# A change to a kernel

A Trainium2 kernel in Tile for eight cores. Each change is traced through the code before it is run; then its result is given, and at the end why.

## The inputs

From the reference program:

~~~python
kernel_name = 'mk_xattn_ffn_d1_seqx_r8_8928dd'
~~~

The reference program's inputs, by name, type and shape, before any split over the cores:

~~~text
x: bfloat16 [32, 128, 128]
ctx_2048: bfloat16 [32, 128, 256]
mask_BxS2_fk1: bfloat16 [32, 128]
L0_xattn_W_src: bfloat16 [256, 256]
L0_xattn_b_src: bfloat16 [256]
L0_xattn_W_tgt: bfloat16 [128, 128]
L0_xattn_b_tgt: bfloat16 [128]
L0_xattn_W_out: bfloat16 [128, 256]
L0_xattn_b_out: bfloat16 [128]
L0_ffn_gate_w: bfloat16 [8, 128]
L0_ffn_gate_b: bfloat16 [8]
L0_ffn_w0: bfloat16 [8, 256, 128]
L0_ffn_b0: bfloat16 [8, 256]
L0_ffn_w1: bfloat16 [8, 256, 128]
L0_ffn_b1: bfloat16 [8, 256]
L0_ffn_w2: bfloat16 [8, 128, 256]
L0_ffn_b2: bfloat16 [8, 128]
~~~

## The kernel

This version passes the check below.

~~~python
import contextlib
import concourse.bass as bass
import concourse.tile as tile
from concourse import mybir
from concourse.libnrt import (
    PhysicalAddress,
    get_dma_mask_from_physical,
    logical_to_physical_core_id,
)
from concourse.masks import make_identity
BF16 = mybir.dt.bfloat16
F16 = mybir.dt.float16
F32 = mybir.dt.float32
ACT = mybir.ActivationFunctionType
ALU = mybir.AluOpType
AX = mybir.AxisListType
CORES = ("core_a", "core_b", "hbm")
SHIFT = 3.0
NE = 8
WARM = 10
def input_shard_spec():
    return {
        "x": (CORES, None, None),
        "ctx_2048": (CORES, None, None),
        "mask_BxS2_fk1": (CORES, None),
        "L0_ffn_w0": (CORES, None, None),
        "L0_ffn_w1": (CORES, None, None),
        "L0_ffn_w2": (CORES, None, None),
        "L0_ffn_b0": (CORES, None),
        "L0_ffn_b1": (CORES, None),
    }
def kernel(tc, ins, outs):
    nc = tc.nc
    pe, dve, act, pool, sp = nc.tensor, nc.vector, nc.scalar, nc.gpsimd, nc.sync
    out = outs[0]
    x, ctxd, mask = ins["x"], ins["ctx_2048"], ins["mask_BxS2_fk1"]
    st = contextlib.ExitStack()
    with st:
        cst = st.enter_context(tc.sbuf_pool(name="cst", bufs=1))
        sb = st.enter_context(tc.sbuf_pool(name="sb", bufs=1))
        ps = st.enter_context(tc.psum_pool(name="ps", bufs=3))
        pss = st.enter_context(tc.psum_pool(name="pss", bufs=1))
        st.enter_context(tc.manual_schedule())
        def psum(shape, dt=F32, name="pt"):
            return ps.tile(shape, dt, name=name, tag="pt")
        def bank(tag, shape, dt=F32):
            return pss.tile(shape, dt, name=tag, tag=tag)
        xs = sb.tile([128, 2, 2, 128], BF16, name="xs")
        ctx = sb.tile([128, 4, 256], BF16, name="ctx")
        wtgt = sb.tile([128, 128], BF16, name="wtgt")
        wsrc = sb.tile([128, 2, 256], BF16, name="wsrc")
        mskr = sb.tile([128, 512], BF16, name="mskr")
        mskb = mskr[:].rearrange("c (a o p j) -> c a o j p", a=2, o=1, j=2)
        bqp = sb.tile([1, 8, 32], BF16, name="bqp")
        w1n = sb.tile([128, 2, 128], BF16, name="w1n")
        w0n = sb.tile([128, 2, 128], BF16, name="w0n")
        w2n = sb.tile([128, 256], BF16, name="w2n")
        b1c = sb.tile([128, 2], BF16, name="b1c")
        b0c = sb.tile([128, 2], BF16, name="b0c")
        wout = sb.tile([128, 256], BF16, name="wout")
        bvc = sb.tile([128, 1], BF16, name="bvc")
        boutr = sb.tile([1, 128], BF16, name="boutr")
        gbb = sb.tile([128, 8], BF16, name="gbb")
        gws = sb.tile([8, 128], BF16, name="gws")
        b2s = sb.tile([8, 128], BF16, name="b2s")
        idf = cst.tile([128, 128], F32, name="idf")
        ones = cst.tile([128, 128], BF16, name="ones")
        shf = cst.tile([128, 1], F32, name="shf")
        mhalf = cst.tile([128, 4], F32, name="mhalf")
        sel = cst.tile([128, 2, 4, 32], BF16, name="sel")
        x2f = sb.tile([128, 2, 256], F16, name="x2f")
        scr = sb.tile([128, 2], F32, name="scr")
        sp.dma_start(out=xs[:].rearrange("p a j d -> p a (j d)"),
                     in_=x[:, :, :].rearrange("b t d -> (b t) d").rearrange("(a p j) d -> p a (j d)", a=2, j=2))
        act.dma_start(out=ctx[:], in_=ctxd[:, :, :].rearrange("b s i -> s b i"))
        make_identity(nc, idf[:])
        dve.memset(ones[:], 1.0)
        dve.memset(shf[:], -SHIFT)
        dve.memset(mhalf[:], -0.5)
        dve.memset(sel[:], 0.0)
        dve.memset(bqp[:], 0.0)
        pd = bank("pacc", [128, 512])
        for i in range(WARM):
            pe.matmul(pd[:], lhsT=ones[:], rhs=ones[:].rearrange("p (o n) -> p o n", o=1).to_broadcast([128, 4, 128]), start=True, stop=True)
        sp.dma_start(out=wsrc[:], in_=ins["L0_xattn_W_src"][:, :].rearrange("(c o) i -> o c i", c=2))
        sp.dma_start(out=wtgt[:], in_=ins["L0_xattn_W_tgt"][:, :])
        mflat = mask[:, :].rearrange("b t -> (b t)")
        sp.dma_start(out=mskr[:], in_=mflat.rearrange("(o n) -> o n", o=1).to_broadcast([128, 512]))
        with nc.allow_non_contiguous_dma(reason="small vectors"):
            sp.dma_start(out=bqp[:, :, 0:16], in_=ins["L0_xattn_b_tgt"][:].rearrange("(o h i) -> o h i", o=1, h=8))
            sp.dma_start(out=w1n[:], in_=ins["L0_ffn_w1"][0, :, :].rearrange("(p c) d -> p c d", c=2))
            sp.dma_start(out=w0n[:], in_=ins["L0_ffn_w0"][0, :, :].rearrange("(p c) d -> p c d", c=2))
            sp.dma_start(out=w2n[:], in_=ins["L0_ffn_w2"][0, :, :])
            pool.dma_start(out=b1c[:], in_=ins["L0_ffn_b1"][0, :].rearrange("(p c) -> p c", c=2))
            pool.dma_start(out=b0c[:], in_=ins["L0_ffn_b0"][0, :].rearrange("(p c) -> p c", c=2))
            sp.dma_start(out=wout[:], in_=ins["L0_xattn_W_out"][:, :])
            pool.dma_start(out=bvc[:], in_=ins["L0_xattn_b_src"][128:256].rearrange("(o c) -> o c", c=1))
            sp.dma_start(out=boutr[:], in_=ins["L0_xattn_b_out"][:].rearrange("(o c) -> o c", o=1))
            sp.dma_start(out=gws[:], in_=ins["L0_ffn_gate_w"][:, :])
            sp.dma_start(out=gbb[:], in_=ins["L0_ffn_gate_b"][:].rearrange("(o c) -> o c", o=1).to_broadcast([128, 8]))
            sp.dma_start(out=b2s[:], in_=ins["L0_ffn_b2"][:, :])
        act.activation(scr[:, 0:1], shf[:], ACT.Exp)
        dve.tensor_copy(sel[:, :, :, 0:16], idf[:].rearrange("p (g h i) -> p g h i", g=2, h=4))
        idb = cst.tile([128, 128], BF16, name="idb")
        dve.tensor_copy(idb[:], idf[:])
        idh = cst.tile([128, 128], F16, name="idh")
        dve.tensor_copy(idh[:], idf[:])
        idh2 = cst.tile([128, 128], F16, name="idh2")
        dve.tensor_scalar(out=idh2[:], in0=idf[:], scalar1=0.5, scalar2=None, op0=ALU.mult)
        dve.memset(x2f[:], 1.0)
        def selw(g):
            return sel[:, g].rearrange("p h i -> p (h i)")
        mvs, rs = {}, {}
        def stats(src, pref):
            bs = sb.tile([128, 2, 6], F32, name=pref + "bs")
            mv = mvs[pref] = sb.tile([128, 2, 2], F32, name=pref + "mv")
            for j in range(2):
                dve.bn_stats(bs[:, j, :], src[:, j, :])
            for j in range(2):
                dve.bn_aggr(mv[:, j, :], bs[:, j, :])
            ve = sb.tile([128, 2], F32, name=pref + "ve")
            dve.tensor_scalar(out=ve[:], in0=mv[:, :, 1], scalar1=1e-5, scalar2=None, op0=ALU.add)
            r = rs[pref] = sb.tile([128, 2], F32, name=pref + "r")
            pool.tensor_tensor(out=r[:], in0=ve[:], in1=mhalf[:, 0:2], op=ALU.pow)
        def normalize(eng, src, dst, pref):
            for j in range(2):
                eng.tensor_scalar(out=dst[:, j, :], in0=src[:, j, :], scalar1=mvs[pref][:, j, 0:1], scalar2=rs[pref][:, j:j + 1], op0=ALU.subtract, op1=ALU.mult)
        xn = sb.tile([128, 2, 2, 128], F32, name="xn")
        xh = sb.tile([128, 2, 2, 128], F16, name="xh")
        xl = sb.tile([128, 2, 2, 128], F16, name="xl")
        qT = sb.tile([128, 2, 2, 2, 128], F16, name="qT")
        kT = sb.tile([128, 2, 2, 2, 128], F16, name="kT")
        ctxT = sb.tile([128, 2, 2, 256], BF16, name="ctxT")
        wqT = sb.tile([128, 2, 128], BF16, name="wqT")
        wkT = sb.tile([128, 2, 2, 128], BF16, name="wkT")
        et = sb.tile([128, 2, 4, 2, 2, 128], F16, name="et")
        pxts, pscs = {}, {}
        def ctx_half(a, eng):
            pct = psum([128, 2, 2, 128], BF16)
            for ic in range(2):
                for b in range(2):
                    pe.transpose(pct[:, ic, b, :], ctx[:, 2 * a + b, ic * 128:(ic + 1) * 128], idb[:])
            eng(ctxT[:, a], pct[:].rearrange("p c b s -> p c (b s)"))
        def xt_half(a, eng):
            pxt = pxts[a] = bank(f"psc{2 + a}", [128, 2, 128])
            for j in range(2):
                pe.transpose(pxt[:, j, :], xn[:, a, j, :], idf[:])
            eng(xh[:, a], pxt[:])
        def xl_half(a):
            dve.tensor_tensor(out=xl[:, a], in0=pxts[a][:], in1=xh[:, a], op=ALU.subtract)
        def q_half(a):
            pq = psum([128, 2, 2, 128])
            for g in range(2):
                pe.matmul(pq[:, g], lhsT=wqT[:, g, :], rhs=xh[:, a], start=True, stop=False)
                pe.matmul(pq[:, g], lhsT=bqp[0:1, 4 * g:4 * g + 4, :].rearrange("o h i -> o (h i)"),
                          rhs=ones[0:1, :].rearrange("p (o n) -> p o n", o=1).to_broadcast([1, 2, 128]), start=False, stop=True)
            dve.tensor_tensor(out=qT[:, a], in0=pq[:], in1=mskb[:, a].to_broadcast([128, 2, 2, 128]), op=ALU.mult)
        def k_half(a, eng):
            pk = psum([128, 2, 256])
            for g in range(2):
                for ic in range(2):
                    pe.matmul(pk[:, g, :], lhsT=wkT[:, ic, g, :], rhs=ctxT[:, a, ic, :], start=ic == 0, stop=ic == 1)
            eng(kT[:, a].rearrange("p g b s -> p g (b s)"), pk[:])
        def score_half(a):
            psc = pscs[a] = [bank(f"psc{h}", [128, 2, 2, 128]) for h in range(4)]
            for b in range(2):
                for g in range(2):
                    for h in range(4):
                        pe.matmul(psc[h][:, b, g, :].rearrange("p (j t) -> p j t", j=2),
                                  lhsT=kT[32 * h:32 * h + 32, a, g, b, :],
                                  rhs=qT[32 * h:32 * h + 32, a, g, :, 64 * b:64 * b + 64],
                                  start=True, stop=True, skip_group_check=True)
        def exp_half(a):
            for h in range(4):
                act.activation(et[:, a, h].rearrange("p b g t -> p (b g t)"), pscs[a][h][:].rearrange("p b g t -> p (b g t)"), ACT.Exp, bias=shf[:, 0:1], scale=0.25)
        stats(xs[:, 0], "l10")
        stats(xs[:, 1], "l11")
        normalize(dve, xs[:, 0], xn[:, 0], "l10")
        normalize(pool, xs[:, 1], xn[:, 1], "l11")
        ctx_half(0, dve.tensor_copy)
        pwk = psum([128, 2, 2, 128])
        for ic in range(2):
            for g in range(2):
                pe.matmul(pwk[:, ic, g, :], lhsT=wsrc[:, 0, ic * 128:(ic + 1) * 128], rhs=selw(g), start=True, stop=True)
        act.copy(wkT[:], pwk[:])
        pwq = psum([128, 2, 128])
        for g in range(2):
            pe.matmul(pwq[:, g, :], lhsT=wtgt[:], rhs=selw(g), start=True, stop=True)
        act.copy(wqT[:], pwq[:])
        xt_half(0, act.copy)
        k_half(0, act.copy)
        q_half(0)
        xl_half(0)
        ctx_half(1, dve.tensor_copy)
        score_half(0)
        exp_half(0)
        xt_half(1, dve.tensor_copy)
        k_half(1, dve.tensor_copy)
        q_half(1)
        xl_half(1)
        w1p = sb.tile([128, 2, 128], F16, name="w1p")
        w0p = sb.tile([128, 2, 128], F16, name="w0p")
        for wp, wn, bc in ((w1p, w1n, b1c), (w0p, w0n, b0c)):
            for c in range(2):
                pool.tensor_tensor(out=wp[:, c, :], in0=wn[:, c, :], in1=wn[:, c, 127:128].to_broadcast([128, 128]), op=ALU.subtract)
            pool.tensor_copy(wp[:, :, 127], bc[:])
        mine = sb.tile([128, 6, 128], F16, name="mine")
        pw2 = psum([128, 2, 128], BF16)
        for c in range(2):
            pe.transpose(pw2[:, c, :], w2n[:].rearrange("p (h c) -> p c h", c=2)[:, c, :], idb[:])
        dve.tensor_copy(mine[:, 4:6], pw2[:])
        pw = psum([128, 4, 128], F16)
        for c in range(2):
            pe.transpose(pw[:, c, :], w1p[:, c, :], idh[:])
        for c in range(2):
            pe.transpose(pw[:, 2 + c, :], w0p[:, c, :], idh[:])
        dve.tensor_copy(mine[:, 0:4], pw[:])
        score_half(1)
        exp_half(1)
        act.activation(scr[:, 1:2], shf[:], ACT.Silu)
        pwt = psum([128, 2, 128], BF16)
        for ic in range(2):
            pe.transpose(pwt[:, ic, :], wsrc[:, 1, ic * 128:(ic + 1) * 128], idb[:])
        wvT = sb.tile([128, 2, 128], BF16, name="wvT")
        dve.tensor_copy(wvT[:], pwt[:])
        pcv = bank("pacc", [128, 136])
        for b in range(4):
            pe.matmul(pcv[:, 128 + b:129 + b], lhsT=mskr[0:1, b * 128:(b + 1) * 128], rhs=ones[0:1, 0:1], start=True, stop=True, skip_group_check=True)
        ind = sb.tile([128, 4], F32, name="ind")
        dve.tensor_scalar(out=ind[:], in0=pcv[:, 128:132], scalar1=0.0, scalar2=None, op0=ALU.not_equal)
        va = sb.tile([128, 4, 8, 17], F16, name="va")
        pool.tensor_copy(va[:, :, :, 16], ind[:].rearrange("p (b h) -> p b h", h=1).to_broadcast([128, 4, 8]))
        bvb = sb.tile([128, 128], BF16, name="bvb")
        pool.tensor_copy(bvb[:], bvc[:, 0:1].to_broadcast([128, 128]))
        pv = psum([128, 4, 128])
        for b in range(4):
            for ic in range(2):
                pe.matmul(pv[:, b, :], lhsT=ctxT[:, b // 2, ic, 128 * (b % 2):128 * (b % 2) + 128], rhs=wvT[:, ic, :], start=ic == 0, stop=ic == 1)
        dve.tensor_tensor(out=va[:, :, :, 0:16], in0=pv[:].rearrange("p b (h i) -> p b h i", h=8),
                          in1=ind[:].rearrange("p (b h i) -> p b h i", h=1, i=1).to_broadcast([128, 4, 8, 16]), op=ALU.mult)
        wall = sb.tile([128, 8, 6, 128], F16, name="wall")
        with tc.collective(replica_groups=[list(range(8))], shared_outs=[wall[:]], sems=1) as cc:
            inc = cc.remote_dma_broadcast_einops(wall[:].rearrange("p r c d -> p r (c d)"), mine[:].rearrange("p c d -> p (c d)"), remote_sem=cc.sems[0], repeat="R p f -> S p R f")
            cc.wait_inc(cc.sems[0], inc, acquire=[wall[:]])
        pwt2 = psum([128, 3, 128], BF16)
        for ic in range(2):
            pe.transpose(pwt2[:, ic, :], wout[:, ic * 128:(ic + 1) * 128], idb[:])
        pe.transpose(pwt2[:, 2, 0:8], gws[:], idb[0:8, 0:8])
        woT = sb.tile([128, 2, 128], BF16, name="woT")
        dve.tensor_copy(woT[:], pwt2[:, 0:2, :])
        gwT = sb.tile([128, 8], F32, name="gwT")
        dve.tensor_copy(gwT[:], pwt2[:, 2, 0:8])
        woF = sb.tile([128, 128], F32, name="woF")
        pool.tensor_copy(woF[:], woT[:, 1, :])
        pe.matmul(pcv[:, 0:128], lhsT=bvb[:], rhs=woT[:, 1, :], start=True, stop=False, skip_group_check=True)
        pe.matmul(pcv[:, 0:128], lhsT=ones[0:1, :], rhs=boutr[:], start=False, stop=True, skip_group_check=True)
        cv = sb.tile([128, 128], F32, name="cv")
        dve.tensor_copy(cv[:], pcv[:, 0:128])
        xb = sb.tile([128, 2, 2, 128], F32, name="xb")
        for a in range(2):
            pool.tensor_tensor(out=xb[:, a], in0=xs[:, a], in1=cv[:].rearrange("p (j d) -> p j d", j=1).to_broadcast([128, 2, 128]), op=ALU.add)
        rd = sb.tile([128, 2, 2, 8], F32, name="rd")
        u = sb.tile([128, 2, 2, 128], F32, name="u")
        uT = sb.tile([128, 2, 2, 128], F32, name="uT")
        x1 = sb.tile([128, 2, 2, 128], F32, name="x1")
        n2 = sb.tile([128, 2, 2, 128], F32, name="n2")
        x2T = sb.tile([128, 2, 2, 128], F32, name="x2T")
        gT = sb.tile([8, 2, 2, 128], F16, name="gT")
        gb = sb.tile([128, 2, 8, 256], F16, name="gb")
        xg = sb.tile([128, 2, 8, 256], F16, name="xg")
        lgs, tops, ges, ths, ggs = {}, {}, {}, {}, {}
        def av_half(a):
            pu = bank("pacc", [128, 2, 8, 17])
            for b in range(2):
                for g in range(2):
                    for h in range(4):
                        pe.matmul(pu[:, b, g * 4 + h, :], lhsT=et[:, a, h, b, g, :], rhs=va[:, 2 * a + b, g * 4 + h, :], start=True, stop=True, skip_group_check=True)
            dve.reciprocal(rd[:, a], pu[:, :, :, 16])
            dve.tensor_tensor(out=u[:, a].rearrange("p b (h i) -> p (b h) i", h=8),
                              in0=pu[:, :, :, 0:16].rearrange("p b h i -> p (b h) i"),
                              in1=rd[:, a].rearrange("p b (h i) -> p (b h) i", i=1).to_broadcast([128, 16, 16]), op=ALU.mult)
        def proj_half(a):
            po = psum([128, 2, 128])
            for j in range(2):
                pe.matmul(po[:, j, :], lhsT=xh[:, a, j, :], rhs=woT[:, 0, :], start=j == 0, stop=False, skip_group_check=True)
                pe.matmul(po[:, j, :], lhsT=xl[:, a, j, :], rhs=woT[:, 0, :], start=False, stop=False, skip_group_check=True)
            put = psum([128, 2, 128])
            for b in range(2):
                pe.transpose(put[:, b, :], u[:, a, b, :], idf[:])
            act.copy(uT[:, a].rearrange("c j (b p) -> c b j p", b=2), put[:].rearrange("c b (j p) -> c b j p", j=2))
            for j in range(2):
                pe.matmul(po[:, j, :], lhsT=uT[:, a, j, :], rhs=woF[:], start=False, stop=True, skip_group_check=True)
            dve.tensor_tensor(out=x1[:, a], in0=po[:], in1=xb[:, a], op=ALU.add)
        def trans_half(a):
            pnt = psum([128, 2, 128])
            for j in range(2):
                pe.transpose(pnt[:, j, :], n2[:, a, j, :], idf[:])
            act.copy(x2T[:, a], pnt[:])
            dve.tensor_copy(x2f[0:127, a].rearrange("c (j p) -> c j p", j=2), pnt[0:127])
        def gate_half(a):
            pl = psum([128, 2, 8])
            for j in range(2):
                pe.matmul(pl[:, j, :], lhsT=x2T[:, a, j, :], rhs=gwT[:], start=True, stop=True)
            lg = sb.tile([128, 2, 8], F32, name=f"lg{a}")
            dve.tensor_tensor(out=lg[:], in0=pl[:], in1=gbb[:].rearrange("p (j e) -> p j e", j=1).to_broadcast([128, 2, 8]), op=ALU.add)
            top = sb.tile([128, 2, 8], F32, name=f"top{a}")
            for j in range(2):
                dve.max(top[:, j, :], lg[:, j, :])
            s12 = sb.tile([128, 2, 1], F32, name=f"s12{a}")
            dve.tensor_tensor(out=s12[:], in0=top[:, :, 0:1], in1=top[:, :, 1:2], op=ALU.add)
            ce = sb.tile([128, 2, 8], F32, name=f"ce{a}")
            dve.scalar_tensor_tensor(out=ce[:], in0=s12[:].to_broadcast([128, 2, 8]), scalar=-0.5, in1=lg[:], op0=ALU.mult, op1=ALU.add)
            th = ths[a] = sb.tile([128, 2, 8], F32, name=f"th{a}")
            act.activation(th[:], ce[:], ACT.Tanh)
            ge = ges[a] = sb.tile([128, 2, 8], F32, name=f"ge{a}")
            dve.tensor_tensor(out=ge[:], in0=lg[:], in1=top[:, :, 1:2].to_broadcast([128, 2, 8]), op=ALU.is_ge)
        def gate2_half(a):
            gg = ggs[a] = sb.tile([128, 2, 8], F16, name=f"gg{a}")
            dve.scalar_tensor_tensor(out=gg[:], in0=ths[a][:], scalar=1.0, in1=ges[a][:], op0=ALU.add, op1=ALU.mult)
        def spread(a, ep, eng):
            gg = ggs[a]
            pg = bank(f"psc{2 + ep % 2}", [128, 2, 2, 128]) if a == 0 else psum([128, 2, 2, 128])
            for i in range(2):
                for j in range(2):
                    pe.matmul(pg[:, i, j, :], lhsT=gg[:, j, 2 * ep + i:2 * ep + i + 1].to_broadcast([128, 128]), rhs=idh2[:], start=True, stop=True)
            act.copy(gb[:, a, 2 * ep:2 * ep + 2].rearrange("p e (j n) -> p e j n", j=2), pg[:])
            eng.tensor_tensor(
                out=xg[:, a, 2 * ep:2 * ep + 2], in0=gb[:, a, 2 * ep:2 * ep + 2],
                in1=x2f[:, a].rearrange("c (e n) -> c e n", e=1).to_broadcast([128, 2, 256]), op=ALU.mult)
        def gtrans(a):
            pgt = psum([8, 2, 128], F16)
            for j in range(2):
                pe.transpose(pgt[:, j, :], ggs[a][:, j, :], idh[:])
            dve.tensor_scalar(out=gT[:, a], in0=pgt[:], scalar1=0.5, scalar2=None, op0=ALU.mult)
        y = sb.tile([128, 2, 2, 128], BF16, name="y")
        sl = sb.tile([128, 2, 8, 512], F16, name="sl")
        ag = sb.tile([128, 2, 8, 2, 256], F16, name="ag")
        paccs = {}
        def up(a, e):
            p1 = bank(f"psc{e % 2}", [128, 512])
            for c in range(2):
                pe.matmul(p1[:, c * 256:(c + 1) * 256], lhsT=wall[:, e, c, :], rhs=x2f[:, a], start=True, stop=True)
            act.activation(sl[:, a, e, :], p1[:], ACT.Silu)
        def gated(a, e, tag=None):
            p0 = bank(tag or f"psc{2 + e % 2}", [128, 512])
            for c in range(2):
                pe.matmul(p0[:, c * 256:(c + 1) * 256], lhsT=wall[:, e, 2 + c, :], rhs=xg[:, a, e, :], start=True, stop=True)
            dve.tensor_tensor(out=ag[:, a, e].rearrange("p c n -> p (c n)"), in0=p0[:], in1=sl[:, a, e, :], op=ALU.mult)
        def down(a, e):
            if e == 0:
                paccs[a] = bank("pacc", [128, 2, 128])
            for c in range(2):
                for j in range(2):
                    pe.matmul(paccs[a][:, j, :], lhsT=ag[:, a, e, c, j * 128:(j + 1) * 128], rhs=wall[:, e, 4 + c, :], start=e == 0 and c == 0 and j == 0, stop=False, skip_group_check=True)
        def finish_half(a):
            for j in range(2):
                pe.matmul(paccs[a][:, j, :], lhsT=gT[:, a, j, :], rhs=b2s[:], start=False, stop=True, skip_group_check=True)
            dve.tensor_tensor(out=y[:, a], in0=paccs[a][:], in1=x1[:, a], op=ALU.add)
        av_half(0)
        proj_half(0)
        stats(x1[:, 0], "l20")
        av_half(1)
        normalize(dve, x1[:, 0], n2[:, 0], "l20")
        proj_half(1)
        trans_half(0)
        stats(x1[:, 1], "l21")
        up(0, 0)
        up(0, 1)
        gate_half(0)
        up(0, 2)
        gate2_half(0)
        up(0, 3)
        normalize(dve, x1[:, 1], n2[:, 1], "l21")
        spread(0, 0, dve)
        trans_half(1)
        up(0, 4)
        spread(0, 1, pool)
        gate_half(1)
        gated(0, 0)
        gate2_half(1)
        up(0, 5)
        spread(0, 2, pool)
        gated(0, 1)
        down(0, 0)
        up(0, 6)
        spread(0, 3, pool)
        up(0, 7)
        gtrans(0)
        for e in range(2, 8):
            gated(0, e)
            down(0, e - 1)
            up(1, e - 2)
            if e < 6:
                spread(1, e - 2, pool)
        gtrans(1)
        up(1, 6)
        gated(1, 0)
        down(0, 7)
        finish_half(0)
        up(1, 7)
        for e in range(1, 8):
            gated(1, e)
            down(1, e - 1)
        down(1, 7)
        finish_half(1)
        every = sb.tile([128, 8, 2, 256], BF16, name="every")
        orow = out[:, :, :].rearrange("b t d -> (b t) d").rearrange("(r a p j) d -> p r a (j d)", r=8, a=2, j=2)
        with tc.collective(replica_groups=[list(range(8))], shared_outs=[every[:]], sems=2) as cc:
            for arm in tc.SwitchCoreId([mybir.EngineType.Pool, mybir.EngineType.SP], n=256):
                rank = arm.logical % 8
                p0id = logical_to_physical_core_id(arm.logical - rank, arm.node_id_4, trn_type="TRN2")
                pa = PhysicalAddress.from_phys(p0id, node_id=arm.node_id_4)
                m = get_dma_mask_from_physical(int(arm) % 128, p0id)
                if rank:
                    for a in range(2):
                        cc.remote_dma(every[:, rank, a, :], y[:, a].rearrange("p j d -> p (j d)"), remote_sem=cc.sems[a], pid=pa.pnc, routing_id=pa.rid, dma_engine_mask=m)
                else:
                    tot = 0
                    for r in range(1, 8):
                        pr = logical_to_physical_core_id(arm.logical + r, arm.node_id_4, trn_type="TRN2")
                        tot += bin(get_dma_mask_from_physical(pr, p0id)).count("1")
                    cc.wait_entry_barrier(synchronizes=[every[:]])
                    for a in range(2):
                        cc.wait_inc(cc.sems[a], tot, acquire=[every[:, :, a, :]])
                    for a in range(2):
                        sp.dma_start(out=orow[:, 0, a, :], in_=y[:, a].rearrange("p j d -> p (j d)"))
                        sp.dma_start(out=orow[:, 1:8, a, :], in_=every[:, 1:8, a, :])
~~~

## The check

Each version is built for the chip and then run in the instruction-level simulator with its race detector on. The run must end, and the outputs must be finite and agree with the reference within bounds. A version can fail by a data race, a semaphore race, a deadlock, NaN or inf, wrong values, a read of memory that it has not written, or a refusal by the build. The simulator fills memory that was never written with NaN and refuses most reads of bytes that still belong to an earlier tile. Tile gives a tile its slot at its first write; tiles of one tag take their slots in the order in which the code first writes them, while other ready work may be reordered; a deadlock over slots is found when the kernel is built.

## Change 1, to the kernel above

~~~diff
--- before.py
+++ after.py
@@ -17,7 +17,7 @@
 CORES = ("core_a", "core_b", "hbm")
 SHIFT = 3.0
 NE = 8
-WARM = 10
+WARM = 7
 def input_shard_spec():
     return {
         "x": (CORES, None, None),
@@ -45,13 +45,17 @@
             return ps.tile(shape, dt, name=name, tag="pt")
         def bank(tag, shape, dt=F32):
             return pss.tile(shape, dt, name=tag, tag=tag)
+        misc = bank("misc", [128, 512])
+        def warm(n):
+            for _ in range(n):
+                pe.matmul(misc[:, 272:512], lhsT=ones[:], rhs=ones2[:, 0:240], start=False, stop=False, skip_group_check=True)
         xs = sb.tile([128, 2, 2, 128], BF16, name="xs")
         ctx = sb.tile([128, 4, 256], BF16, name="ctx")
         wtgt = sb.tile([128, 128], BF16, name="wtgt")
         wsrc = sb.tile([128, 2, 256], BF16, name="wsrc")
         mskr = sb.tile([128, 512], BF16, name="mskr")
         mskb = mskr[:].rearrange("c (a o p j) -> c a o j p", a=2, o=1, j=2)
-        bqp = sb.tile([1, 8, 32], BF16, name="bqp")
+        bqp = sb.tile([128, 8, 32], BF16, name="bqp")
         w1n = sb.tile([128, 2, 128], BF16, name="w1n")
         w0n = sb.tile([128, 2, 128], BF16, name="w0n")
         w2n = sb.tile([128, 256], BF16, name="w2n")
@@ -59,12 +63,13 @@
         b0c = sb.tile([128, 2], BF16, name="b0c")
         wout = sb.tile([128, 256], BF16, name="wout")
         bvc = sb.tile([128, 1], BF16, name="bvc")
-        boutr = sb.tile([1, 128], BF16, name="boutr")
+        boutr = sb.tile([128, 128], BF16, name="boutr")
         gbb = sb.tile([128, 8], BF16, name="gbb")
         gws = sb.tile([8, 128], BF16, name="gws")
         b2s = sb.tile([8, 128], BF16, name="b2s")
         idf = cst.tile([128, 128], F32, name="idf")
         ones = cst.tile([128, 128], BF16, name="ones")
+        ones2 = cst.tile([128, 512], BF16, name="ones2")
         shf = cst.tile([128, 1], F32, name="shf")
         mhalf = cst.tile([128, 4], F32, name="mhalf")
         sel = cst.tile([128, 2, 4, 32], BF16, name="sel")
@@ -74,20 +79,21 @@
                      in_=x[:, :, :].rearrange("b t d -> (b t) d").rearrange("(a p j) d -> p a (j d)", a=2, j=2))
         act.dma_start(out=ctx[:], in_=ctxd[:, :, :].rearrange("b s i -> s b i"))
         make_identity(nc, idf[:])
+        dve.memset(ones2[:], 1.0)
         dve.memset(ones[:], 1.0)
         dve.memset(shf[:], -SHIFT)
         dve.memset(mhalf[:], -0.5)
         dve.memset(sel[:], 0.0)
         dve.memset(bqp[:], 0.0)
-        pd = bank("pacc", [128, 512])
+        dve.memset(boutr[:], 0.0)
         for i in range(WARM):
-            pe.matmul(pd[:], lhsT=ones[:], rhs=ones[:].rearrange("p (o n) -> p o n", o=1).to_broadcast([128, 4, 128]), start=True, stop=True)
+            pe.matmul(misc[:], lhsT=ones2[:, 0:128], rhs=ones2[:], start=True, stop=True)
         sp.dma_start(out=wsrc[:], in_=ins["L0_xattn_W_src"][:, :].rearrange("(c o) i -> o c i", c=2))
         sp.dma_start(out=wtgt[:], in_=ins["L0_xattn_W_tgt"][:, :])
         mflat = mask[:, :].rearrange("b t -> (b t)")
         sp.dma_start(out=mskr[:], in_=mflat.rearrange("(o n) -> o n", o=1).to_broadcast([128, 512]))
         with nc.allow_non_contiguous_dma(reason="small vectors"):
-            sp.dma_start(out=bqp[:, :, 0:16], in_=ins["L0_xattn_b_tgt"][:].rearrange("(o h i) -> o h i", o=1, h=8))
+            sp.dma_start(out=bqp[0:1, :, 0:16], in_=ins["L0_xattn_b_tgt"][:].rearrange("(o h i) -> o h i", o=1, h=8))
             sp.dma_start(out=w1n[:], in_=ins["L0_ffn_w1"][0, :, :].rearrange("(p c) d -> p c d", c=2))
             sp.dma_start(out=w0n[:], in_=ins["L0_ffn_w0"][0, :, :].rearrange("(p c) d -> p c d", c=2))
             sp.dma_start(out=w2n[:], in_=ins["L0_ffn_w2"][0, :, :])
@@ -95,7 +101,7 @@
             pool.dma_start(out=b0c[:], in_=ins["L0_ffn_b0"][0, :].rearrange("(p c) -> p c", c=2))
             sp.dma_start(out=wout[:], in_=ins["L0_xattn_W_out"][:, :])
             pool.dma_start(out=bvc[:], in_=ins["L0_xattn_b_src"][128:256].rearrange("(o c) -> o c", c=1))
-            sp.dma_start(out=boutr[:], in_=ins["L0_xattn_b_out"][:].rearrange("(o c) -> o c", o=1))
+            sp.dma_start(out=boutr[0:1, :], in_=ins["L0_xattn_b_out"][:].rearrange("(o c) -> o c", o=1))
             sp.dma_start(out=gws[:], in_=ins["L0_ffn_gate_w"][:, :])
             sp.dma_start(out=gbb[:], in_=ins["L0_ffn_gate_b"][:].rearrange("(o c) -> o c", o=1).to_broadcast([128, 8]))
             sp.dma_start(out=b2s[:], in_=ins["L0_ffn_b2"][:, :])
@@ -118,10 +124,8 @@
                 dve.bn_stats(bs[:, j, :], src[:, j, :])
             for j in range(2):
                 dve.bn_aggr(mv[:, j, :], bs[:, j, :])
-            ve = sb.tile([128, 2], F32, name=pref + "ve")
-            dve.tensor_scalar(out=ve[:], in0=mv[:, :, 1], scalar1=1e-5, scalar2=None, op0=ALU.add)
             r = rs[pref] = sb.tile([128, 2], F32, name=pref + "r")
-            pool.tensor_tensor(out=r[:], in0=ve[:], in1=mhalf[:, 0:2], op=ALU.pow)
+            pool.scalar_tensor_tensor(out=r[:], in0=mv[:, :, 1], scalar=1e-5, in1=mhalf[:, 0:2], op0=ALU.add, op1=ALU.pow)
         def normalize(eng, src, dst, pref):
             for j in range(2):
                 eng.tensor_scalar(out=dst[:, j, :], in0=src[:, j, :], scalar1=mvs[pref][:, j, 0:1], scalar2=rs[pref][:, j:j + 1], op0=ALU.subtract, op1=ALU.mult)
@@ -142,18 +146,17 @@
                     pe.transpose(pct[:, ic, b, :], ctx[:, 2 * a + b, ic * 128:(ic + 1) * 128], idb[:])
             eng(ctxT[:, a], pct[:].rearrange("p c b s -> p c (b s)"))
         def xt_half(a, eng):
-            pxt = pxts[a] = bank(f"psc{2 + a}", [128, 2, 128])
+            pxt = pxts[a] = misc[:, 0:256].rearrange("p (j n) -> p j n", j=2)
             for j in range(2):
                 pe.transpose(pxt[:, j, :], xn[:, a, j, :], idf[:])
-            eng(xh[:, a], pxt[:])
+            eng(xh[:, a], pxt)
         def xl_half(a):
-            dve.tensor_tensor(out=xl[:, a], in0=pxts[a][:], in1=xh[:, a], op=ALU.subtract)
+            dve.tensor_tensor(out=xl[:, a], in0=pxts[a], in1=xh[:, a], op=ALU.subtract)
         def q_half(a):
             pq = psum([128, 2, 2, 128])
             for g in range(2):
                 pe.matmul(pq[:, g], lhsT=wqT[:, g, :], rhs=xh[:, a], start=True, stop=False)
-                pe.matmul(pq[:, g], lhsT=bqp[0:1, 4 * g:4 * g + 4, :].rearrange("o h i -> o (h i)"),
-                          rhs=ones[0:1, :].rearrange("p (o n) -> p o n", o=1).to_broadcast([1, 2, 128]), start=False, stop=True)
+                pe.matmul(pq[:, g], lhsT=bqp[:, 4 * g:4 * g + 4, :].rearrange("o h i -> o (h i)"), rhs=ones2[:, 0:256], start=False, stop=True)
             dve.tensor_tensor(out=qT[:, a], in0=pq[:], in1=mskb[:, a].to_broadcast([128, 2, 2, 128]), op=ALU.mult)
         def k_half(a, eng):
             pk = psum([128, 2, 256])
@@ -173,10 +176,32 @@
         def exp_half(a):
             for h in range(4):
                 act.activation(et[:, a, h].rearrange("p b g t -> p (b g t)"), pscs[a][h][:].rearrange("p b g t -> p (b g t)"), ACT.Exp, bias=shf[:, 0:1], scale=0.25)
+        w1p = sb.tile([128, 2, 128], F16, name="w1p")
+        w0p = sb.tile([128, 2, 128], F16, name="w0p")
+        wfix = sb.tile([128, 2, 2], F32, name="wfix")
+        mine = sb.tile([128, 6, 128], F16, name="mine")
+        wall = sb.tile([128, 8, 6, 128], F16, name="wall")
+        every = sb.tile([128, 8, 2, 256], BF16, name="every")
+        def expert_fold():
+            for i, (wp, wn, bc) in enumerate(((w1p, w1n, b1c), (w0p, w0n, b0c))):
+                dve.tensor_copy(wfix[:, i, :], wn[:, :, 127])
+                for c in range(2):
+                    dve.tensor_scalar(out=wp[:, c, :], in0=wn[:, c, :], scalar1=wfix[:, i, c:c + 1], scalar2=None, op0=ALU.subtract)
+                dve.tensor_copy(wp[:, :, 127], bc[:])
+        def expert_turn():
+            pw2 = psum([128, 2, 128], BF16)
+            for c in range(2):
+                pe.transpose(pw2[:, c, :], w2n[:].rearrange("p (h c) -> p c h", c=2)[:, c, :], idb[:])
+            dve.tensor_copy(mine[:, 4:6], pw2[:])
+            pw = psum([128, 4, 128], F16)
+            for c in range(2):
+                pe.transpose(pw[:, c, :], w1p[:, c, :], idh[:])
+            for c in range(2):
+                pe.transpose(pw[:, 2 + c, :], w0p[:, c, :], idh[:])
+            dve.tensor_copy(mine[:, 0:4], pw[:])
         stats(xs[:, 0], "l10")
         stats(xs[:, 1], "l11")
         normalize(dve, xs[:, 0], xn[:, 0], "l10")
-        normalize(pool, xs[:, 1], xn[:, 1], "l11")
         ctx_half(0, dve.tensor_copy)
         pwk = psum([128, 2, 2, 128])
         for ic in range(2):
@@ -187,34 +212,23 @@
         for g in range(2):
             pe.matmul(pwq[:, g, :], lhsT=wtgt[:], rhs=selw(g), start=True, stop=True)
         act.copy(wqT[:], pwq[:])
+        cc = st.enter_context(tc.collective(replica_groups=[list(range(8))], shared_outs=[wall[:], every[:]], sems=3))
         xt_half(0, act.copy)
+        normalize(dve, xs[:, 1], xn[:, 1], "l11")
+        expert_fold()
         k_half(0, act.copy)
         q_half(0)
-        xl_half(0)
         ctx_half(1, dve.tensor_copy)
         score_half(0)
         exp_half(0)
+        xl_half(0)
         xt_half(1, dve.tensor_copy)
         k_half(1, dve.tensor_copy)
         q_half(1)
+        expert_turn()
+        inc = cc.remote_dma_broadcast_einops(wall[:].rearrange("p r c d -> p r (c d)"), mine[:].rearrange("p c d -> p (c d)"), remote_sem=cc.sems[0], repeat="R p f -> S p R f")
+        cc.wait_inc(cc.sems[0], inc, acquire=[wall[:]])
         xl_half(1)
-        w1p = sb.tile([128, 2, 128], F16, name="w1p")
-        w0p = sb.tile([128, 2, 128], F16, name="w0p")
-        for wp, wn, bc in ((w1p, w1n, b1c), (w0p, w0n, b0c)):
-            for c in range(2):
-                pool.tensor_tensor(out=wp[:, c, :], in0=wn[:, c, :], in1=wn[:, c, 127:128].to_broadcast([128, 128]), op=ALU.subtract)
-            pool.tensor_copy(wp[:, :, 127], bc[:])
-        mine = sb.tile([128, 6, 128], F16, name="mine")
-        pw2 = psum([128, 2, 128], BF16)
-        for c in range(2):
-            pe.transpose(pw2[:, c, :], w2n[:].rearrange("p (h c) -> p c h", c=2)[:, c, :], idb[:])
-        dve.tensor_copy(mine[:, 4:6], pw2[:])
-        pw = psum([128, 4, 128], F16)
-        for c in range(2):
-            pe.transpose(pw[:, c, :], w1p[:, c, :], idh[:])
-        for c in range(2):
-            pe.transpose(pw[:, 2 + c, :], w0p[:, c, :], idh[:])
-        dve.tensor_copy(mine[:, 0:4], pw[:])
         score_half(1)
         exp_half(1)
         act.activation(scr[:, 1:2], shf[:], ACT.Silu)
@@ -223,9 +237,9 @@
             pe.transpose(pwt[:, ic, :], wsrc[:, 1, ic * 128:(ic + 1) * 128], idb[:])
         wvT = sb.tile([128, 2, 128], BF16, name="wvT")
         dve.tensor_copy(wvT[:], pwt[:])
-        pcv = bank("pacc", [128, 136])
+        pcv = misc[:, 0:136]
         for b in range(4):
-            pe.matmul(pcv[:, 128 + b:129 + b], lhsT=mskr[0:1, b * 128:(b + 1) * 128], rhs=ones[0:1, 0:1], start=True, stop=True, skip_group_check=True)
+            pe.matmul(pcv[:, 128 + b:129 + b], lhsT=mskr[:, b * 128:(b + 1) * 128], rhs=idb[:, 0:1], start=True, stop=True, skip_group_check=True)
         ind = sb.tile([128, 4], F32, name="ind")
         dve.tensor_scalar(out=ind[:], in0=pcv[:, 128:132], scalar1=0.0, scalar2=None, op0=ALU.not_equal)
         va = sb.tile([128, 4, 8, 17], F16, name="va")
@@ -238,10 +252,6 @@
                 pe.matmul(pv[:, b, :], lhsT=ctxT[:, b // 2, ic, 128 * (b % 2):128 * (b % 2) + 128], rhs=wvT[:, ic, :], start=ic == 0, stop=ic == 1)
         dve.tensor_tensor(out=va[:, :, :, 0:16], in0=pv[:].rearrange("p b (h i) -> p b h i", h=8),
                           in1=ind[:].rearrange("p (b h i) -> p b h i", h=1, i=1).to_broadcast([128, 4, 8, 16]), op=ALU.mult)
-        wall = sb.tile([128, 8, 6, 128], F16, name="wall")
-        with tc.collective(replica_groups=[list(range(8))], shared_outs=[wall[:]], sems=1) as cc:
-            inc = cc.remote_dma_broadcast_einops(wall[:].rearrange("p r c d -> p r (c d)"), mine[:].rearrange("p c d -> p (c d)"), remote_sem=cc.sems[0], repeat="R p f -> S p R f")
-            cc.wait_inc(cc.sems[0], inc, acquire=[wall[:]])
         pwt2 = psum([128, 3, 128], BF16)
         for ic in range(2):
             pe.transpose(pwt2[:, ic, :], wout[:, ic * 128:(ic + 1) * 128], idb[:])
@@ -253,7 +263,7 @@
         woF = sb.tile([128, 128], F32, name="woF")
         pool.tensor_copy(woF[:], woT[:, 1, :])
         pe.matmul(pcv[:, 0:128], lhsT=bvb[:], rhs=woT[:, 1, :], start=True, stop=False, skip_group_check=True)
-        pe.matmul(pcv[:, 0:128], lhsT=ones[0:1, :], rhs=boutr[:], start=False, stop=True, skip_group_check=True)
+        pe.matmul(pcv[:, 0:128], lhsT=ones[:], rhs=boutr[:], start=False, stop=True, skip_group_check=True)
         cv = sb.tile([128, 128], F32, name="cv")
         dve.tensor_copy(cv[:], pcv[:, 0:128])
         xb = sb.tile([128, 2, 2, 128], F32, name="xb")
@@ -270,7 +280,7 @@
         xg = sb.tile([128, 2, 8, 256], F16, name="xg")
         lgs, tops, ges, ths, ggs = {}, {}, {}, {}, {}
         def av_half(a):
-            pu = bank("pacc", [128, 2, 8, 17])
+            pu = misc[:, 0:272].rearrange("p (b h i) -> p b h i", b=2, h=8)
             for b in range(2):
                 for g in range(2):
                     for h in range(4):
@@ -279,15 +289,18 @@
             dve.tensor_tensor(out=u[:, a].rearrange("p b (h i) -> p (b h) i", h=8),
                               in0=pu[:, :, :, 0:16].rearrange("p b h i -> p (b h) i"),
                               in1=rd[:, a].rearrange("p b (h i) -> p (b h) i", i=1).to_broadcast([128, 16, 16]), op=ALU.mult)
-        def proj_half(a):
-            po = psum([128, 2, 128])
+        pos = {}
+        def proj_half(a, eng):
+            po = pos[a] = psum([128, 2, 128])
             for j in range(2):
                 pe.matmul(po[:, j, :], lhsT=xh[:, a, j, :], rhs=woT[:, 0, :], start=j == 0, stop=False, skip_group_check=True)
                 pe.matmul(po[:, j, :], lhsT=xl[:, a, j, :], rhs=woT[:, 0, :], start=False, stop=False, skip_group_check=True)
             put = psum([128, 2, 128])
             for b in range(2):
                 pe.transpose(put[:, b, :], u[:, a, b, :], idf[:])
-            act.copy(uT[:, a].rearrange("c j (b p) -> c b j p", b=2), put[:].rearrange("c b (j p) -> c b j p", j=2))
+            eng(uT[:, a].rearrange("c j (b p) -> c b j p", b=2), put[:].rearrange("c b (j p) -> c b j p", j=2))
+        def proj2_half(a):
+            po = pos[a]
             for j in range(2):
                 pe.matmul(po[:, j, :], lhsT=uT[:, a, j, :], rhs=woF[:], start=False, stop=True, skip_group_check=True)
             dve.tensor_tensor(out=x1[:, a], in0=po[:], in1=xb[:, a], op=ALU.add)
@@ -348,39 +361,41 @@
             dve.tensor_tensor(out=ag[:, a, e].rearrange("p c n -> p (c n)"), in0=p0[:], in1=sl[:, a, e, :], op=ALU.mult)
         def down(a, e):
             if e == 0:
-                paccs[a] = bank("pacc", [128, 2, 128])
+                paccs[a] = misc[:, 0:256].rearrange("p (j n) -> p j n", j=2)
             for c in range(2):
                 for j in range(2):
                     pe.matmul(paccs[a][:, j, :], lhsT=ag[:, a, e, c, j * 128:(j + 1) * 128], rhs=wall[:, e, 4 + c, :], start=e == 0 and c == 0 and j == 0, stop=False, skip_group_check=True)
         def finish_half(a):
             for j in range(2):
                 pe.matmul(paccs[a][:, j, :], lhsT=gT[:, a, j, :], rhs=b2s[:], start=False, stop=True, skip_group_check=True)
-            dve.tensor_tensor(out=y[:, a], in0=paccs[a][:], in1=x1[:, a], op=ALU.add)
+            dve.tensor_tensor(out=y[:, a], in0=paccs[a], in1=x1[:, a], op=ALU.add)
         av_half(0)
-        proj_half(0)
+        proj_half(0, dve.tensor_copy)
+        proj2_half(0)
         stats(x1[:, 0], "l20")
         av_half(1)
+        proj_half(1, act.copy)
         normalize(dve, x1[:, 0], n2[:, 0], "l20")
-        proj_half(1)
         trans_half(0)
-        stats(x1[:, 1], "l21")
+        proj2_half(1)
         up(0, 0)
         up(0, 1)
         gate_half(0)
+        stats(x1[:, 1], "l21")
         up(0, 2)
         gate2_half(0)
         up(0, 3)
+        spread(0, 0, dve)
         normalize(dve, x1[:, 1], n2[:, 1], "l21")
-        spread(0, 0, dve)
+        spread(0, 1, dve)
         trans_half(1)
         up(0, 4)
-        spread(0, 1, pool)
+        gated(0, 0)
+        spread(0, 2, pool)
         gate_half(1)
-        gated(0, 0)
+        gated(0, 1)
+        up(0, 5)
         gate2_half(1)
-        up(0, 5)
-        spread(0, 2, pool)
-        gated(0, 1)
         down(0, 0)
         up(0, 6)
         spread(0, 3, pool)
@@ -398,30 +413,30 @@
         down(0, 7)
         finish_half(0)
         up(1, 7)
-        for e in range(1, 8):
-            gated(1, e)
-            down(1, e - 1)
+        gated(1, 1, "psc3")
+        for e in range(2, 8):
+            gated(1, e, f"psc{(2, 3, 0, 1)[e % 4]}")
+            down(1, e - 2)
+        down(1, 6)
         down(1, 7)
         finish_half(1)
-        every = sb.tile([128, 8, 2, 256], BF16, name="every")
         orow = out[:, :, :].rearrange("b t d -> (b t) d").rearrange("(r a p j) d -> p r a (j d)", r=8, a=2, j=2)
-        with tc.collective(replica_groups=[list(range(8))], shared_outs=[every[:]], sems=2) as cc:
-            for arm in tc.SwitchCoreId([mybir.EngineType.Pool, mybir.EngineType.SP], n=256):
-                rank = arm.logical % 8
-                p0id = logical_to_physical_core_id(arm.logical - rank, arm.node_id_4, trn_type="TRN2")
-                pa = PhysicalAddress.from_phys(p0id, node_id=arm.node_id_4)
-                m = get_dma_mask_from_physical(int(arm) % 128, p0id)
-                if rank:
-                    for a in range(2):
-                        cc.remote_dma(every[:, rank, a, :], y[:, a].rearrange("p j d -> p (j d)"), remote_sem=cc.sems[a], pid=pa.pnc, routing_id=pa.rid, dma_engine_mask=m)
-                else:
-                    tot = 0
-                    for r in range(1, 8):
-                        pr = logical_to_physical_core_id(arm.logical + r, arm.node_id_4, trn_type="TRN2")
-                        tot += bin(get_dma_mask_from_physical(pr, p0id)).count("1")
-                    cc.wait_entry_barrier(synchronizes=[every[:]])
-                    for a in range(2):
-                        cc.wait_inc(cc.sems[a], tot, acquire=[every[:, :, a, :]])
-                    for a in range(2):
-                        sp.dma_start(out=orow[:, 0, a, :], in_=y[:, a].rearrange("p j d -> p (j d)"))
-                        sp.dma_start(out=orow[:, 1:8, a, :], in_=every[:, 1:8, a, :])
+        for arm in tc.SwitchCoreId([mybir.EngineType.Pool, mybir.EngineType.SP], n=256):
+            rank = arm.logical % 8
+            p0id = logical_to_physical_core_id(arm.logical - rank, arm.node_id_4, trn_type="TRN2")
+            pa = PhysicalAddress.from_phys(p0id, node_id=arm.node_id_4)
+            m = get_dma_mask_from_physical(int(arm) % 128, p0id)
+            if rank:
+                for a in range(2):
+                    cc.remote_dma(every[:, rank, a, :], y[:, a].rearrange("p j d -> p (j d)"), remote_sem=cc.sems[1 + a], pid=pa.pnc, routing_id=pa.rid, dma_engine_mask=m)
+            else:
+                tot = 0
+                for r in range(1, 8):
+                    pr = logical_to_physical_core_id(arm.logical + r, arm.node_id_4, trn_type="TRN2")
+                    tot += bin(get_dma_mask_from_physical(pr, p0id)).count("1")
+                cc.wait_entry_barrier(synchronizes=[every[:]])
+                for a in range(2):
+                    cc.wait_inc(cc.sems[1 + a], tot, acquire=[every[:, :, a, :]])
+                for a in range(2):
+                    sp.dma_start(out=orow[:, 0, a, :], in_=y[:, a].rearrange("p j d -> p (j d)"))
+                    sp.dma_start(out=orow[:, 1:8, a, :], in_=every[:, 1:8, a, :])
~~~

### Trace

1. The diff, hunk by hunk.
 - `WARM` goes from 10 to 7.
 - New tile `misc` (PSUM tag "misc", [128,512] F32, one bank); new helper `warm`; `bqp` grows to 128 partitions.
 - `boutr` grows to 128 partitions; `ones2` [128,512] BF16 is new.
 - Memsets for `ones2` and `boutr`; the warm-up matmuls write `misc` instead of tag "pacc". The `bqp` and `boutr` loads land on `[0:1]`.
 - `stats` drops `ve` and uses `pool.scalar_tensor_tensor` with add, then pow.
 - `xt_half`/`xl_half` use `misc[:, 0:256]` instead of psc2/psc3; the bias matmul of `q_half` contracts 128 rows.
 - `expert_fold`/`expert_turn` move earlier, with the fold on the Vector engine through `wfix`; `normalize` of l11 moves there too.
 - One collective with `sems=3` opens earlier; the broadcast moves ahead of `score_half(1)`.
 - `pcv`, `pu`, `paccs` become views of `misc`; `proj_half` is split; the schedule of `spread`, `gated`, `down` changes.
 - The last exchange uses `cc.sems[1 + a]`.

2. PSUM space. Before: tag "pt" with 3 slots, "pacc", "psc0" to "psc3", 8 banks. After, does any "pacc" call remain? `pd`, `pcv`, `pu` and `paccs` are all changed, so 3 + 4 + 1 = 8 banks. SBUF gains are `ones2` (1 KiB) and `wfix`, with `ve` gone; fewer partitions reserved the same bytes anyway.

3. `warm` reads `ones2` and uses start=False. Is it ever called? No printed line calls it, so no instruction comes from it.

4. Zero-padded operands. `dve.memset(bqp[:], 0.0)` and `dve.memset(boutr[:], 0.0)` precede the loads into `[0:1]`, so Tile orders write after write. With rows 1 to 127 zero, the 128-row contraction against ones gives exactly row 0. `rhs=ones2[:, 0:256]` is 2-D against `pq[:, g]` [128,2,128]; 256 elements each. The old warm-up matched a 2-D output with a [128,4,128] operand, so equal counts with different ranks are accepted. For the mask, `lhsT=mskr[:, ...]` with `rhs=idb[:,0:1]` selects row 0, and all 128 rows of `mskr` are loaded by broadcast. `idb` is written well before.

5. `misc` from end to end.
 - The warm-up writes all 512 columns with start=True.
 - `xt_half(0)` writes 0:256; ScalarE copies to `xh`; `xl_half(0)` reads `pxts[0]`. Does `xt_half(1)` overwrite it first? `xl_half(0)` is now placed just before `xt_half(1)`, so the overlap orders the PE behind that read.
 - `xl_half(1)` precedes the mask matmuls at columns 128 to 131, although `score_half(1)` comes between.
 - `ind` reads 128:132; later the two bias matmuls accumulate in 0:128 and `cv` reads them. No other matmul falls in this bank between that start=True and the accumulate: the PE code between them is nothing.
 - `av_half(0)` writes 0:272 after `cv`; `av_half(1)` follows after `u[:, 0]` was read.
 Accesses from two engines to one bank of one tile are serialised by Tile, so disjoint columns do not collide either.

6. The `down` group. `start=e == 0 and c == 0 and j == 0` clears the bits of the bank; the Trainium skill's PSUM page says this covers the whole 2 KiB bank, so j=1 finds clear bits and overwrites. Does another start=True hit `misc` while the group is open? From `down(0,0)` to `finish_half(0)` the PE writes only psc tags and "pt" tiles. `down(1,0)` is issued inside the e=2 trip, after `finish_half(0)`; its write waits for that read. The second half runs `down(1,0)` to `down(1,5)` in the loop, then 6 and 7: all eight experts, once each.

7. Slots of psc tags at the end. `gated(1,0)` psc2, `gated(1,1)` psc3, e=2 psc0, e=3 psc1, e=4 psc2, e=5 psc3, e=6 psc0, e=7 psc1. The last `up` uses are `up(1,6)` on psc0 and `up(1,7)` on psc1, both earlier in code. Each earlier tile has its final reader before the next writer, so no cycle.
 In the first half: `spread(0,0)` psc2, `spread(0,1)` psc3, `gated(0,0)` psc2, `spread(0,2)` psc2, `gated(0,1)` psc3, `spread(0,3)` psc3. `gated(0,1)` needs `xg[0,1]` from `spread(0,0)`, and `gated(0,2)` needs `spread(0,1)`; both precede.

8. "pt" with 3 slots and `po` held longer. Sequence: po0, put0, po1, put1, pnt0, pl0. Taken as a ring: s0, s1, s2, s0, s1, s2. put1 waits for the x1 add of `proj2_half(0)`, already coded. pnt0 waits for the copy of put0. pl0 waits for po1, whose last use is in `proj2_half(1)`, coded before `gate_half(0)`. Taken as a ring, had that call come after, the build would lock; it does not.

9. Reads before writes in the new order. `normalize(dve, x1[:, 0], ...)` follows `stats(x1[:, 0])`; `trans_half(0)` precedes `up(0,0)` and `gate_half(0)`; `stats(x1[:, 1])` follows `proj2_half(1)`; `trans_half(1)` follows n2[1]; `gate2_half(1)` precedes `spread(1,0)`. `uT` is written in `proj_half` before `proj2_half`. `ggs[0]` exists before `spread(0,0)`. All hold.

10. Expert weights. `wfix` takes column 127 in F32 before the subtraction; `wp[:, :, 127]` is written last. The scalar is [128,1] F32 and the arithmetic is unchanged. Transposes into `mine` follow, then the broadcast. Nothing rewrites `mine`.

11. `pool.scalar_tensor_tensor` with add and pow: both tensor inputs are in SBUF, which GpSimd may read; pow on GpSimd was already used through `tensor_tensor`. The value (var + 1e-5)^-0.5 is the same. The Trainium skill does not say whether GpSimd accepts this form, so a refusal stays possible but nothing printed supports one.

12. The collective. The removed block is the second entry handshake for `every`. Is a remote write into `every` still ordered after rank 0 declared it? `every` is in `shared_outs` of the same `cc`, opened before any send, and nothing local writes it. All cores send the broadcast before the final send. Rank 0 calls `cc.wait_entry_barrier(synchronizes=[every[:]])` after a broadcast in the same collective; whether a second wait on one barrier can be met depends on builder lines not printed.
 Semaphores: the broadcast counts on `sems[0]`, the halves on `sems[1]` and `sems[2]`, so a wait cannot be met by another stream. `tot` is counted as before. The sender lines precede each core's own `wait_inc`, so no circle between cores.
 `st.enter_context` places `cc` last on the stack, so it closes first, before the schedule and the pools.

13. Weighing. No certain fault was met. Riskiest new access is the reuse of `misc` for every accumulator; it is closed by the move of `xl_half(0)` ahead of `xt_half(1)` and by `finish_half(0)` ahead of `down(1,0)`. Residual doubt lies in the GpSimd operand form and the shared entry barrier. The forecast is that the version passes.

Verdict before the run: it passes the check (chance of passing: 77 in 100).

### Result

The version was refused by the build.

~~~text
ValueError: I-200: Engine Pool is invalid for TensorScalarPtr instruction. Must be DVE. A scalar_tensor_tensor runs only on the Vector engine (DVE), and the compiler refuses the program. Use nc.vector.scalar_tensor_tensor
~~~

## Trying a fix

The message says that engine Pool is invalid for a TensorScalarPtr instruction, because `scalar_tensor_tensor` runs only on the Vector engine. Change 1 folded the two instructions of `stats` into one line, `pool.scalar_tensor_tensor(... op0=ALU.add, op1=ALU.pow)`, and that line set the refusal off. Step 11 left the operand form open but ruled no fault. A repair has to form (var + 1e-5)^-0.5 with accepted instructions. The kernel that passes already runs `tensor_scalar` on Pool in `normalize(pool, ...)` and a pow `tensor_tensor` on Pool in `stats`. Two Pool instructions therefore keep the addition off the Vector engine, as the change wanted, with the same pow form as before. The two other `scalar_tensor_tensor` calls, for `ce` and `gg`, already use `dve`.

~~~diff
--- before.py
+++ after.py
@@ -126,5 +126,7 @@
                 dve.bn_aggr(mv[:, j, :], bs[:, j, :])
             r = rs[pref] = sb.tile([128, 2], F32, name=pref + "r")
-            pool.scalar_tensor_tensor(out=r[:], in0=mv[:, :, 1], scalar=1e-5, in1=mhalf[:, 0:2], op0=ALU.add, op1=ALU.pow)
+            ve = sb.tile([128, 2], F32, name=pref + "ve")
+            pool.tensor_scalar(out=ve[:], in0=mv[:, :, 1], scalar1=1e-5, scalar2=None, op0=ALU.add)
+            pool.tensor_tensor(out=r[:], in0=ve[:], in1=mhalf[:, 0:2], op=ALU.pow)
         def normalize(eng, src, dst, pref):
             for j in range(2):
~~~

Both instructions are kinds that the passing kernel issues on Pool, and their arithmetic is that of the old `stats`. The tile `ve` adds 8 bytes per partition for each of four calls, and its read follows its write on the same partitions. The risk that remains lies in what the refusal may have hidden: the single collective with its late `wait_entry_barrier`, and the many uses of `misc`. Neither shows a certain fault in the printed lines. Chance of passing: 80 in 100.

The patched version passed the check.

The run confirms that the build accepts both Pool instructions and that nothing behind the refusal fails the check; the patched version was not run on a chip. The patch cures the fault for the check. It gives up the single fused instruction, and the add stays off the Vector engine. "8 bytes per partition" counts the data of `ve`; an SBUF slot is padded to 32 bytes per partition.

## Why change 1 failed

The message supplies the deciding rule: an engine must accept the instruction form itself, whatever its operands and operations are. Before change 1, `stats` kept to accepted forms, an add by `dve.tensor_scalar` and a power by `pool.tensor_tensor`. Shapes, values and order play no part in the refusal.

On a chip. The build refuses this version, so no program exists and nothing reaches a chip.

The trace in hindsight. Step 11 went wrong. It took the earlier `pool.tensor_tensor` with `pow` as evidence for another instruction form, named the refusal as possible, and set it aside because "nothing printed supports one". In the printed kernel both other calls of this form, for `ce` and `gg`, are on `dve`, and `stats` had split the add from the power. These were hints that the new pairing had no precedent, though no proof.

Step 12 left open whether the later `cc.wait_entry_barrier` can be met in the shared collective. The patched version keeps that collective and passed the check. The same step says that the sender lines precede each core's own `wait_inc`. That holds for the broadcast only: on ranks 1 to 7 the final `cc.remote_dma` stands after `cc.wait_inc(cc.sems[0], ...)` and sends `y`, which depends on `wall`. There is still no circle, because no core's broadcast depends on a final send.

Step 13 credited "the move of `xl_half(0)` ahead of `xt_half(1)`". In the kernel before change 1 that call already stood ahead of `xt_half(1)`; change 1 moved it later, to the line just before, so the conclusion about `misc` is unaffected.

To carry over. When a change fuses two instructions into one, or moves an instruction to another engine, check that the engine accepts the instruction form; an engine that ran `tensor_tensor` with `pow` may still be refused `scalar_tensor_tensor`.
